# A change to a kernel

A Trainium2 kernel in raw Bass. Each change is traced through the code before it is run; then its result is given, and at the end why.

## The inputs

From the reference program:

~~~python
kernel_name = 'mk_gnn_preln_d4_gnn_r8_570dd1'
~~~

The reference program's inputs, by name, type and shape:

~~~text
x: float32 [6250, 64]
src: int32 [206250]
dst: int32 [206250]
edge_attr_32: float32 [206250, 32]
edge_attr_64: float32 [206250, 64]
L0_gnn_beta: float32 [1]
L1_gnn_eps: float32 [1]
L1_gnn_W1: float32 [64, 128]
L1_gnn_b1: float32 [128]
L1_gnn_gamma1: float32 [128]
L1_gnn_beta1: float32 [128]
L1_gnn_W2: float32 [128, 64]
L1_gnn_b2: float32 [64]
L1_gnn_gamma2: float32 [64]
L1_gnn_beta2: float32 [64]
L2_gnn_W_e: float32 [160, 64]
L2_gnn_b_e: float32 [64]
L2_gnn_W_v: float32 [128, 64]
L2_gnn_b_v: float32 [64]
~~~

## The kernel

This version passes the check below. Parts that the changes do not touch are left out, as marked.

~~~python
import numpy as np
import concourse.bass as bass
from concourse import mybir
from contextlib import ExitStack
F32 = mybir.dt.float32
I32 = mybir.dt.int32
I16 = mybir.dt.int16
F16 = mybir.dt.float16
ALU = mybir.AluOpType
ACT = mybir.ActivationFunctionType
AX = mybir.AxisListType
N, E, D = 6250, 206250, 64
D_EDGE = 32
P = 128
NT = -(-N // P)
NPAD = P * NT
NROWS = NPAD + P
G = 14
C = -(-E // (P * G))
PART = 8
NS = 4
GROUPS = C // NS
T = C * G
EC = G * P
W = 64
NO_NODE = 16384
MAX_PASSES = N // W + 1
BIG = 1.0e30
LN_EPS = BN_EPS = 1e-5
ROW0 = D + 2
ST0 = 2 * D + 3
S_DEN, S_MAX, S_EA, S_DEG = D, D + 1, D + 2, 2 * D + 2
NQ = -(-NPAD // 512)
PAIRS = T // 2
CP = G // 2
PW = 12
PH = PW // 2
CR = 4
CU = 4
CW = W + PW
NB = 224
# ... lines 42 to 48 stand in the diff
    with ctx:
        def sb(name, shape, dt=F32):
            return ctx.enter_context(nc.sbuf_tensor(name, shape, dt))
        def ps(name, shape):
            return ctx.enter_context(nc.psum_tensor(name, shape, F32))
        def sem(name):
            return ctx.enter_context(nc.semaphore(name))
        def dram(name, shape, dt=F32):
            return nc.dram_tensor(name, shape, dt, kind="Internal").ap()
        h0_rows = dram("h0_rows", (NPAD, ROW0))
        h_rows = [dram(f"h_rows{i}", (NPAD, D)) for i in range(3)]
        win_rows = [dram(f"win_rows{i}", (NROWS, D)) for i in range(2)]
        state0 = dram("state0", (NROWS, ST0))
        sums = [dram(f"sums{i}", (NROWS, D)) for i in range(3)]
        span_d = dram("span_d", (C, 2))
        rel_rows = dram("rel_rows", (C, EC), I16)
        pair_d = dram("pair_d", (2, PAIRS))
        edge_counts = dram("edge_counts", (P, NROWS * NT), F16)
        x = sb("x", [P, NT, D])
        h = sb("h", [P, NT, D])
        h_flat = h[:, :, :].rearrange("p t f -> p (t f)")
        tmp = sb("tmp", [P, NT, D])
        arena = sb("arena", [P, NT * ST0])
        state = arena[:, :].rearrange("p (t f) -> p t f", f=ST0)
        cat = arena[:, 0:NT * 2 * D].rearrange("p (t f) -> p t f", f=2 * D)
        y1t = arena[:, 0:NPAD]
        hT = sb("hT", [P, NPAD])
        ident = sb("ident", [P, P])
        halves = sb("halves", [P, D])
        dense = sb("dense", [1, 1], I32)
        tests = sb("tests", [1, 8])
        col = sb("col", [P, 8, NT])
        w1_sb = sb("w1_sb", [D, 2 * D])
        w2_sb = sb("w2_sb", [2 * D, D])
        wsd_sb = sb("wsd_sb", [D + 1, 2 * D])
        wv_sb = sb("wv_sb", [2 * D, D])
        bv_sb = sb("bv_sb", [P, D])
        par = sb("par", [P, 8])
        bn1 = sb("bn1", [P, NQ, 6])
        bna = sb("bna", [P, 8])
        src_sb = sb("src_sb", [P, T + (NS - 1) * G], I32)
        dcol = sb("dcol", [P, T])
        iota_row = sb("iota_row", [P, 2, W])
        iota_col = sb("iota_col", [P, 2])
        base0 = sb("base0", [1, C], I32)
        base = sb("base", [1, C], I32)
        spans = sb("spans", [P, C, 2])
        stat = sb("stat", [P, 8])
        stat2 = sb("stat2", [P, 2 * CP])
        passes = sb("passes", [1, 2], I32)
        idx = sb("idx", [P, NS, G], I32)
        g = sb("g", [P, NS, G, ROW0])
# ... lines 101 to 106 stand in the diff
        drow = sb("drow", [W, 2, EC], I16)
        ea = sb("ea", [P, 2, G, D + 1])
        win = sb("win", [W + D_EDGE, 2, D])
        sc = sb("sc", [P, 2, 4, G])
        st_in = sb("st_in", [W, ST0])
        st_out = sb("st_out", [W, ST0])
        mrg = sb("mrg", [W, 2, 8])
        rel16 = weighted[:, :, :].rearrange("p g w -> p (g w)").bitcast(I16)[:, 0:EC]
        key, key_next, src_row = hT[:, 0:T], hT[:, T:2 * T], hT[:, 2 * T:3 * T]
        pair_min, pair_max = h_flat[:, 0:PAIRS + 2], h_flat[0:1, PAIRS + 2:2 * PAIRS + 2]
        offset = h_flat[0:1, 2 * PAIRS + 2:3 * PAIRS + 2].bitcast(I32)
        quotient, dst, place = (edge_space[:, i * T:(i + 1) * T] for i in range(3))
        iota_wide, offset_f = edge_space[:, 3 * T:3 * T + PW * NT], edge_space[0:1, 3 * T + 600:3 * T + 600 + PAIRS]
        one16 = tmp[:, :, :].rearrange("p t f -> p (t f)").bitcast(F16)
# ... lines 121 to 131 stand in the diff
                  for space in (arena[:, 0:NB * NT // 2], edge_space[:, 0:NB * NT // 2])]
        ps_x = ps("ps_x", [P, 16, W])
        ps_t = ps("ps_t", [P, 16, P])
        ps_ab = ps("ps_ab", [P, 2, 512])
        ps_a, ps_b = ps_ab[:, 0, :], ps_ab[:, 1, :]
        turned = ps_t[:, :, :].rearrange("p a b -> p (a b)")[:, 0:G * W].rearrange("p (g w) -> p g w", w=W)
        pair_banks = [ps_t[:, 0:8, :].rearrange("p (b x) c -> p b (x c)", b=2),
                      ps_t[:, 8:16, :].rearrange("p (b x) c -> p b (x c)", b=2),
                      ps_x[:, :, :].rearrange("p (b x) c -> p b (x c)", b=2), ps_ab[:, :, :]]
        banks = [ps_t[:, 4 * i:4 * i + 4, :].rearrange("p a b -> p (a b)") for i in range(4)]
        def iota_rows():
            return iota_row[:, 1, :].rearrange("p (o w) -> p o w", o=1).to_broadcast([P, G, W])
        def per_edge(a):
            return a.rearrange("p (g o) -> p g o", o=1).to_broadcast([P, G, W])
        def per_node(a):
            return a.rearrange("p (t o) -> p t o", o=1).to_broadcast([P, NT, D])
        def node_rows(table, width):
            return table[0:NPAD, 0:width].rearrange("(p t) f -> p t f", t=NT)
        s_load = sem("s_load")
        s_vec = sem("s_vec")
        s_act = sem("s_act")
        s_pool = sem("s_pool")
        s_pe = sem("s_pe")
        s_store = sem("s_store")
        s_spans = sem("s_spans")
        s_pairs = sem("s_pairs")
        s_tail = sem("s_tail")
        c_made, c_counted, c_copied = sem("c_made"), sem("c_counted"), sem("c_copied")
        c_stored = sem("c_stored")
        d_loaded = [sem("d_loaded0"), sem("d_loaded1")]
        d_split, d_parts, d_product, d_copied = sem("d_split"), sem("d_parts"), sem("d_product"), sem("d_copied")
        d_rows, d_added = sem("d_rows"), sem("d_added")
        d_fetched, d_gathered = sem("d_fetched"), sem("d_gathered")
        counts = {}
        def bump(which, ins, by=1):
            ins.then_inc(which, by)
            counts[which.name] = counts.get(which.name, 0) + by
            return counts.get(which.name, 0)
        def at(which):
            return counts.get(which.name, 0)
        def link(eng, ins):
            eng.wait_ge(s_vec, bump(s_vec, ins))
        with nc.Block() as block:
            @block.sync
            def _(sp):
                def load(dst, src):
                    bump(s_load, sp.dma_start(dst, src), 16)
                load(x[:, :, :], x_in.rearrange("(p t) f -> p t f", t=NT))
                load(src_sb[:, 0:T], src_c)
                load(arena[:, 0:T].bitcast(I32), dst_c)
                load(hT[0:C, 0:EC].bitcast(I32), dst_r)
                with nc.allow_non_contiguous_dma("a value per partition"):
                    load(par[:, 0:1], b1.rearrange("(p o) -> p o", o=1))
                    load(par[:, 1:2], gamma1.rearrange("(p o) -> p o", o=1))
# ... lines 186 to 212 left out
            def _(dve):
                dve.memset(ea[:, :, :, D:D + 1], 1.0)
                dve.memset(wsd_sb[D:D + 1, 0:D], 0.0)
                dve.memset(src_sb[:, T:T + (NS - 1) * G], 0)
                link(dve, dve.memset(tmp[:, :, :], 0.0))
                dve.wait_ge(s_load, at(s_load))
        with nc.Block() as block:
            @block.vector
            def _(dve):
                dst, dstf, real = hT[0:C, 0:EC].bitcast(I32), hT[0:C, 2048:2048 + EC], hT[0:C, 4096:4096 + EC]
                link(dve, dve.tensor_copy(dstf, dst))
                link(dve, dve.tensor_reduce(stat[0:C, 0:1], dstf, AX.X, ALU.min))
                link(dve, dve.tensor_scalar(real, dstf, float(N), None, ALU.is_lt))
                link(dve, dve.tensor_tensor(real, dstf, real, ALU.mult))
                link(dve, dve.tensor_reduce(stat[0:C, 2:3], real, AX.X, ALU.max))
                link(dve, dve.tensor_tensor(stat[0:C, 1:2], stat[0:C, 2:3], stat[0:C, 0:1], ALU.subtract))
                counts["spans known"] = at(s_vec)
                link(dve, dve.tensor_scalar(rel16[0:C, :], dstf, stat[0:C, 0:1], None, ALU.subtract))
                counts["rows relative"] = at(s_vec)
                pairs = [v.rearrange("c (q e) -> c q e", q=CP) for v in (dstf, real)]
                link(dve, dve.tensor_reduce(stat2[0:C, 0:CP], pairs[0], AX.X, ALU.min))
                link(dve, dve.tensor_scalar(stat2[0:C, 0:CP], stat2[0:C, 0:CP], float(N), None, ALU.min))
                link(dve, dve.tensor_reduce(stat2[0:C, CP:2 * CP], pairs[1], AX.X, ALU.max))
# ... lines 236 to 243 left out
                link(dve, dve.tensor_copy(dcol[:, 0:T], arena[:, 0:T].bitcast(I32)))
                link(dve, dve.tensor_tensor(
                    dcol[:, 0:T].rearrange("p (c g) -> p c g", g=G),
                    dcol[:, 0:T].rearrange("p (c g) -> p c g", g=G),
                    spans[:, :, 0:1].to_broadcast([P, C, G]), ALU.subtract))
            @block.sync
            def _(sp):
                sp.wait_ge(s_vec, counts["spans known"])
                sp.dma_start(span_d, stat[0:C, 0:2]).then_inc(s_store, 16)
                sp.wait_ge(s_store, 16)
                sp.dma_start(spans[:, :, :], span_d.rearrange("(o c) f -> o c f", o=1)
                             .to_broadcast([P, C, 2])).then_inc(s_spans, 16)
                sp.wait_ge(s_vec, counts["rows relative"])
                sp.dma_start(rel_rows[0:C, :], rel16[0:C, :]).then_inc(s_store, 16)
                sp.wait_ge(s_vec, counts["pairs known"])
                for i in range(2):
                    sp.dma_start(pair_d[i:i + 1, :].rearrange("o (c q) -> (o c) q", q=CP),
                                 stat2[0:C, i * CP:(i + 1) * CP]).then_inc(s_store, 16)
                sp.wait_ge(s_store, 64)
                counts[s_store.name] = 64
                sp.dma_start(pair_min[:, 0:PAIRS], pair_d[0:1, :].to_broadcast([P, PAIRS])).then_inc(s_pairs, 16)
# ... lines 265 to 270 left out
        with nc.Block() as block:
# ... lines 272 to 278 left out
            def _(sp):
# ... lines 280 to 285 left out
                sp.dma_start(edge_counts[:, N * NT:NPAD * NT],
                             onehot[:, :, :, :].rearrange("p s g w -> p (s g w)").bitcast(F16)
# ... lines 288 to 294 left out
        def layernorm_relu():
            mean, var = col[:, 0, :], col[:, 1, :]
            squares = hT[:, 0:NT * D].rearrange("p (t f) -> p t f", f=D)
# ... lines 298 to 315 left out
        def transpose_nodes(rows, width, to):
            first, done = at(s_pe), at(s_vec)
            by_node = to.rearrange("f (p t) -> f t p", t=NT)
            starts = list(range(0, NT, 4))
            with nc.Block() as block:
                @block.tensor
                def _(pe):
                    for n, t0 in enumerate(starts):
                        if n >= 2:
                            pe.wait_ge(s_vec, done + n - 1)
                        for t in range(t0, min(t0 + 4, NT)):
                            last = pe.transpose(banks[n % 2][0:width, (t - t0) * P:(t - t0 + 1) * P],
                                                rows[:, t, :], ident[:, :])
                        bump(s_pe, last)
# ... lines 330 to 338 left out
        def project(weights, rows_in, to, bias, gamma, shift, width, stats):
            pe0, act0 = at(s_pe), at(s_act)
            mv, scale = bna[0:width, 0:2], bna[0:width, 2:3]
            with nc.Block() as block:
# ... lines 343 to 351 left out
                def _(act):
                    for q in range(NQ):
                        n = min(512, NPAD - 512 * q)
                        act.wait_ge(s_pe, pe0 + q + 1)
                        bump(s_act, act.activation(to[:, 512 * q:512 * q + n], banks[q % 2][0:width, 0:n],
                                                   ACT.Identity, bias=bias))
                @block.vector
                def _(dve):
                    for q in range(NQ):
                        n = min(512, N - 512 * q)
                        dve.wait_ge(s_act, act0 + q + 1)
                        link(dve, dve.bn_stats(stats[0:width, q, :], to[:, 512 * q:512 * q + n]))
# ... lines 364 to 366 left out
            with nc.Block() as block:
# ... lines 368 to 376 left out
                def _(act):
                    bump(s_act, act.activation(scale, scale, ACT.Sqrt))
                    act.wait_ge(s_vec, counts["affine"])
                    bump(s_act, act.activation(to, to, ACT.Relu, scale=scale, bias=bna[0:width, 4:5]))
# ... lines 381 to 394 left out
        e = {name: sem("e_" + name) for name in (
# ... lines 396 to 398 left out
            "state", "new_top", "pair", "scales", "scaled", "merged", "stored")}
# ... lines 400 to 403 left out
        def start_counts(eng, *names):
            for name in names:
                eng.sem_inc(e[name], START[name])
# ... lines 407 to 420 left out
        def over_windows(one_pass):
            start_windows()
            n = nc.values_load(passes[0:1, 1:2], min_val=1, max_val=MAX_PASSES)
# ... lines 424 to 431 left out
        def gather_chunks(pool, table, width):
            with pool.Fori(0, GROUPS) as i:
                for j in range(NS):
# ... lines 435 to 437 left out
                    pool.sem_inc(e["gathering"], 1)
                    for t in range(G):
                        pool.indirect_dma_start(
                            g[:, j, t, 0:width], None, table,
                            bass.IndirectOffsetOnAxis(ap=idx[:, j, t:t + 1], axis=0)
# ... lines 443 to 445 left out
        def take_sources(dve, k, j):
            dve.wait_ge(e["summed"], done("summed", k - NS))
            dve.tensor_copy(idx[:, j, :], src_sb[:, bass.ds(k * G, G)]).then_inc(e["idx"], 1)
        def window_of(eng, k):
            return eng.value_load(base[0:1, bass.ds(k, 1)], min_val=0, max_val=N)
        def attention_pass():
            def loads(i, j):
                return i * (NS * 8) + j // 2 * 16 + 16
            def over_chunks(eng, step):
                with eng.Fori(0, GROUPS - 1) as i:
                    for j in range(NS):
                        step(i, j, True)
                for j in range(NS):
                    step(GROUPS - 1, j, j < NS - 1)
            with nc.Block() as block:
# ... lines 461 to 464 left out
                def _(sp):
                    def load_destinations(k, s):
                        sp.wait_ge(e["hot"], done("hot", k - 2))
                        sp.sem_inc(e["loading"], 1)
                        sp.dma_start(drow[:, s, :], rel_rows[bass.ds(k, 1), :]
                                     .to_broadcast([W, EC])).then_inc(e[f"rel{s}"], 16)
                    def load_window(k, s):
                        window = window_of(sp, k)
                        sp.wait_ge(e["dst"], done("dst", k - 2))
                        sp.sem_inc(e["loading"], 1)
                        sp.dma_start(win[0:W, s, :], win_rows[0][bass.ds(window, W), :]
                                     ).then_inc(e[f"win{s}"], 16)
                    def load_attributes(k, s):
                        sp.wait_ge(e["attr_summed"], done("attr_summed", k - 2))
                        sp.sem_inc(e["loading"], 1)
                        sp.dma_start(ea[:, s, :, 0:D], ea64_c[bass.ds(k, 1), :, :, :]
                                     .rearrange("o p g f -> (o p) g f")).then_inc(e[f"attr{s}"], 16)
                    def step(i, j, more):
                        k, s = i * NS + j, j % 2
                        rows = state0[bass.ds(window_of(sp, k), W), :]
# ... lines 485 to 491 left out
                        sp.sem_inc(e["loading"], 1)
                        sp.dma_start(rows, st_out[:, :]).then_inc(e["stored"], 16)
                        sp.wait_ge(e["stored"], k * 16 + 16)
                        sp.sem_inc(e["loading"], 1)
# ... lines 496 to 501 left out
                    over_chunks(sp, step)
                @block.tensor
                def _(pe):
                    start_counts(pe, "dst", "summed", "attr_summed", "turned")
                    def spread_rows(i, j):
# ... lines 507 to 510 left out
                        for t in range(G):
                            last = pe.matmul(ps_x[:, t, :], lhs[0:W, s, t * P:(t + 1) * P],
                                             win[0:W, s, :], start=True, stop=True)
                        last.then_inc(e["dst"], 1)
                    def spread_scores(i, j):
# ... lines 516 to 518 left out
                        pe.sem_inc(e["spreading"], 1)
                        for t in range(G):
                            last = pe.transpose(ps_t[0:W, t, :], sc[:, s, 0, t:t + 1].to_broadcast([P, W]),
                                                ident[:, :])
                            if t + 1 in (PART, G):
                                last.then_inc(e["spread"], 1)
                    def step(i, j, more):
                        k, s = i * NS + j, j % 2
                        for t in range(G):
                            if t in (0, PART):
                                pe.wait_ge(e["p"], k * 2 + (1 if t == 0 else 2))
                                pe.sem_inc(e["turning"], 1)
                            last = pe.transpose(turned[:, t, :], off_window[:, s, t * P:(t + 1) * P],
                                                ident[0:W, 0:W])
                        last.then_inc(e["turned"], 1)
# ... lines 534 to 537 left out
                        for t in range(G):
                            last = pe.matmul(ps_a[0:W, 0:D + 1], weighted[:, t, :], g[:, j, t, 0:D + 1],
                                             start=(t == 0), stop=(t == G - 1))
                        last.then_inc(e["summed"], 1)
# ... lines 542 to 545 left out
                        for t in range(G):
                            last = pe.matmul(ps_b[0:W, 0:D + 1], onehot[:, s, t, :], ea[:, s, t, :],
                                             start=(t == 0), stop=(t == G - 1))
                        last.then_inc(e["attr_summed"], 1)
                    spread_rows(0, 0)
                    spread_scores(0, 0)
                    over_chunks(pe, step)
                @block.vector
                def _(dve):
                    start_counts(dve, "hot", "merged", "score", "product")
                    def one_hots(i, j):
# ... lines 557 to 559 left out
                        dve.tensor_scalar(lhs[0:W, s, :], drow[:, s, :], iota_col[0:W, 1:2], None,
                                          ALU.is_equal)
# ... lines 562 to 576 left out
                    def maxima(i, j):
                        k, s = i * NS + j, j % 2
                        for n, (t0, t1) in enumerate(((0, PART), (PART, G))):
                            part = off_window[:, s, t0 * P:t1 * P].rearrange("w (g p) -> w g p", p=P)
# ... lines 581 to 583 left out
                            dve.sem_inc(e["reducing"], 1)
                            dve.tensor_tensor_reduce(
                                out=part, in0=ps_t[0:W, t0:t1, :], in1=part, scale=1.0,
# ... lines 587 to 592 left out
                    def step(i, j, more):
# ... lines 594 to 596 left out
                        dve.tensor_tensor(onehot[:, s, :, :], per_edge(dcol[:, bass.ds(k * G, G)]),
                                          iota_rows(), ALU.is_equal).then_inc(e["columns"], 1)
# ... lines 599 to 608 left out
                        dve.tensor_tensor(mrg[:, s, 3:4], mrg[:, s, 0:1], mrg[:, s, 1:2],
                                          ALU.subtract).then_inc(e["pair"], 1)
# ... lines 611 to 629 left out
                    over_chunks(dve, step)
                @block.scalar
                def _(act):
                    start_counts(act, "weighted")
                    with act.Fori(0, GROUPS) as i:
                        for j in range(NS):
                            k, s = i * NS + j, j % 2
                            act.wait_ge(e["minus_top"], k + 1)
                            for t0, t1 in ((0, PART), (PART, G)):
                                part = off_window[:, s, t0 * P:t1 * P]
                                act.activation(part, part, ACT.Exp, bias=mrg[:, s, 6:7]).then_inc(e["p"], 1)
# ... lines 641 to 643 left out
                            act.wait_ge(e["pair"], k + 1)
                            act.activation(mrg[:, s, 4:6], mrg[:, s, 2:4], ACT.Exp).then_inc(e["scales"], 1)
        def is_dense(eng):
            return eng.value_load(dense[0:1, 0:1], min_val=0, max_val=1)
        def sum_pass(table, total):
            with nc.Block() as block:
# ... lines 650 to 654 left out
                def _(pe):
                    with pe.If(is_dense(pe) == 0):
                        start_counts(pe, "summed")
                        with pe.Fori(0, GROUPS) as i:
                            for j in range(NS):
# ... lines 660 to 663 left out
                                for t in range(G):
                                    last = pe.matmul(ps_a[0:W, 0:D], onehot[:, j % 2, t, :], g[:, j, t, 0:D],
                                                     start=(t == 0), stop=(t == G - 1))
                                last.then_inc(e["summed"], 1)
                @block.vector
                def _(dve):
                    with dve.If(is_dense(dve) == 0):
# ... lines 671 to 673 left out
                        with dve.Fori(0, GROUPS) as i:
                            for j in range(NS):
# ... lines 676 to 678 left out
                                dve.tensor_tensor(onehot[:, j % 2, :, :], per_edge(dcol[:, bass.ds(k * G, G)]),
                                                  iota_rows(), ALU.is_equal).then_inc(e["hot"], 1)
# ... lines 681 to 690 left out
        def add_window(act, total, k):
            rows = total[bass.ds(window_of(act, k), W), :]
# ... lines 693 to 696 left out
        def message_pass():
            with nc.Block() as block:
# ... lines 699 to 702 left out
                def _(sp):
                    with sp.Fori(0, GROUPS) as i:
                        for j in range(NS):
# ... lines 706 to 708 left out
                            sp.sem_inc(e["loading"], 1)
                            sp.dma_start(drow[:, j % 2, :], rel_rows[bass.ds(k, 1), :]
                                         .to_broadcast([W, EC])).then_inc(e[f"rel{j % 2}"], 16)
                            sp.wait_ge(e["dst"], done("dst", k - 2))
                            sp.sem_inc(e["loading"], 1)
                            sp.dma_start(lhs[W:W + D_EDGE, j % 2, :], ea32_t[:, bass.ds(k * EC, EC)]
                                         ).then_inc(e[f"attr{j % 2}"], 16)
                            sp.dma_start(win[0:W, j % 2, :], win_rows[1][bass.ds(window, W), :]
                                         ).then_inc(e[f"win{j % 2}"], 16)
                @block.tensor
                def _(pe):
                    start_counts(pe, "dst", "summed")
                    with pe.Fori(0, GROUPS) as i:
                        for j in range(NS):
                            k = i * NS + j
                            pe.wait_ge(e["hot"], done("hot", k))
                            pe.wait_ge(e[f"attr{j % 2}"], i * (NS * 8) + j // 2 * 16 + 16)
                            pe.wait_ge(e[f"win{j % 2}"], i * (NS * 8) + j // 2 * 16 + 16)
                            pe.wait_ge(e["score"], done("score", k - 1))
                            for t in range(G):
                                last = pe.matmul(ps_x[:, t, :], lhs[:, j % 2, t * P:(t + 1) * P],
                                                 win[:, j % 2, :], start=True, stop=True)
                            last.then_inc(e["dst"], 1)
                            pe.wait_ge(e["p"], k + 1)
                            pe.wait_ge(e["merged"], done("merged", k - 1))
                            for t in range(G):
                                last = pe.matmul(ps_a[0:W, 0:D], onehot[:, j % 2, t, :], weighted[:, t, :],
                                                 start=(t == 0), stop=(t == G - 1))
                            last.then_inc(e["summed"], 1)
                @block.vector
                def _(dve):
                    start_counts(dve, "hot", "merged", "score")
                    for k in range(NS - 1):
                        take_sources(dve, k, k)
                    with dve.Fori(0, GROUPS) as i:
                        for j in range(NS):
                            k = i * NS + j
                            take_sources(dve, k + (NS - 1), (j + NS - 1) % NS)
                            dve.wait_ge(e["summed"], done("summed", k - 1))
                            dve.tensor_tensor(onehot[:, j % 2, :, :], per_edge(dcol[:, bass.ds(k * G, G)]),
                                              iota_rows(), ALU.is_equal)
                            dve.wait_ge(e[f"rel{j % 2}"], i * (NS * 8) + j // 2 * 16 + 16)
                            dve.tensor_scalar(lhs[0:W, j % 2, :], drow[:, j % 2, :], iota_col[0:W, 1:2], None,
                                              ALU.is_equal).then_inc(e["hot"], 1)
                            dve.wait_ge(e[f"rows{j}"], i * (16 * G) + 16 * G)
                            dve.wait_ge(e["dst"], done("dst", k))
                            dve.tensor_tensor(weighted[:, :, :], g[:, j, :, 0:D], ps_x[:, 0:G, :],
                                              ALU.add).then_inc(e["score"], 1)
                            dve.wait_ge(e["state"], k * 16 + 16)
                            dve.wait_ge(e["summed"], done("summed", k))
                            dve.tensor_tensor(st_out[:, 0:D], st_in[:, 0:D], ps_a[0:W, 0:D],
                                              ALU.add).then_inc(e["merged"], 1)
                @block.scalar
                def _(act):
                    with act.Fori(0, GROUPS) as i:
                        for j in range(NS):
                            k = i * NS + j
                            rows = sums[1][bass.ds(window_of(act, k), W), :]
                            act.dma_start(st_in[:, 0:D], rows).then_inc(e["state"], 16)
                            act.wait_ge(e["score"], done("score", k))
                            act.activation(weighted[:, :, :], weighted[:, :, :], ACT.Relu
                                           ).then_inc(e["p"], 1)
# ... lines 771 to 776 stand in the diff
                pool.iota(iota_wide, pattern=[[1, PW * NT]], base=0, channel_multiplier=0,
                          allow_small_or_imprecise_dtypes=True).then_inc(s_pool, 1)
            @block.vector
            def _(dve):
                first, second, third = pair_min[:, 0:PAIRS], pair_min[:, 1:PAIRS + 1], pair_min[:, 2:PAIRS + 2]
                link(dve, dve.memset(pair_min[:, PAIRS:PAIRS + 2], float(N)))
                def test(place, left, right, most):
                    n = left.shape[-1]
                    link(dve, dve.tensor_tensor(offset_f[:, 0:n], left, right, ALU.subtract))
                    link(dve, dve.tensor_reduce(tests[:, place:place + 1], offset_f[:, 0:n], AX.X, ALU.max))
                    link(dve, dve.tensor_scalar(tests[:, place:place + 1], tests[:, place:place + 1],
                                                float(most), None, ALU.subtract))
                test(0, second[0:1, :], first[0:1, :], PW)
                test(1, pair_max, first[0:1, :], PW - 1)
                test(2, pair_max, second[0:1, :], 0)
                test(3, pair_max, third[0:1, :], -1)
                chunk_ends = pair_min[0:1, CP:PAIRS + 1:CP]
                test(4, chunk_ends, pair_min[0:1, 0:PAIRS:CP], W)
                link(dve, dve.tensor_copy(tests[:, 5:6], first[0:1, 0:1]))
                link(dve, dve.tensor_reduce(tests[:, 6:7], tests[:, 0:6], AX.X, ALU.max))
                link(dve, dve.tensor_scalar(tests[:, 6:7], tests[:, 6:7], 0.0, None, ALU.is_le))
                link(dve, dve.tensor_copy(dense[:, :], tests[:, 6:7]))
                link(dve, dve.tensor_tensor(
                    offset_f.rearrange("o (c q) -> o c q", q=CP),
                    first[0:1, :].rearrange("o (c q) -> o c q", q=CP),
                    spans[0:1, :, 0:1].to_broadcast([1, C, CP]), ALU.subtract))
                link(dve, dve.tensor_scalar(offset_f, offset_f, 0.0, float(W), ALU.max, ALU.min))
                link(dve, dve.tensor_copy(offset, offset_f))
                whole = quotient.bitcast(I32)
                link(dve, dve.tensor_copy(key, src_sb[:, 0:T]))
                link(dve, dve.tensor_scalar(src_row, key, 1.0 / NT, None, ALU.mult))
                link(dve, dve.tensor_copy(whole, src_row))
                link(dve, dve.tensor_copy(src_row, whole))
                link(dve, dve.scalar_tensor_tensor(key, src_row, -float(NT), key, ALU.mult, ALU.add))
                for wrong, step in ((ALU.is_lt, -1.0), (ALU.is_ge, 1.0)):
                    link(dve, dve.tensor_scalar(key_next, key, 0.0 if step < 0 else float(NT), step,
                                                wrong, ALU.mult))
                    link(dve, dve.tensor_tensor(src_row, src_row, key_next, ALU.add))
                    link(dve, dve.scalar_tensor_tensor(key, key_next, -float(NT), key, ALU.mult, ALU.add))
                link(dve, dve.tensor_tensor(
                    dst.rearrange("p (c g) -> p c g", g=G), dcol[:, :].rearrange("p (c g) -> p c g", g=G),
                    spans[:, :, 0:1].to_broadcast([P, C, G]), ALU.add))
                for to, mins in ((key_next, second), (key, first)):
                    link(dve, dve.tensor_tensor(
                        place.rearrange("p (q s) -> p q s", s=2), dst.rearrange("p (q s) -> p q s", s=2),
                        mins.rearrange("p (q o) -> p q o", o=1).to_broadcast([P, PAIRS, 2]), ALU.subtract))
                    link(dve, dve.scalar_tensor_tensor(to, place, float(NT), key, ALU.mult, ALU.add))
                link(dve, dve.tensor_copy(src_row16[:, 0:T], src_row))
                link(dve, dve.tensor_scalar(key_next16[:, 0:T], key_next, 2000.0, -2000.0, ALU.min, ALU.max))
                dve.wait_ge(s_pool, 5)
                link(dve, dve.tensor_copy(iota16, iota_wide))
                link(dve, dve.scalar_tensor_tensor(halves[:, :], ident[:, D:2 * D], 1.0 / SPLIT, ident[:, 0:D],
                                                   ALU.mult, ALU.add))
# ... lines 830 to 841 stand in the diff
                def tile_hots(to, keys, first):
                    n = to.shape[1]
                    dve.tensor_tensor(to, iota_tiles[:, first:first + n, :],
                                      keys.rearrange("p (o g) -> p o g", o=1).to_broadcast([P, n, G]),
                                      ALU.is_equal)
                def source_hots(v, start, first):
# ... lines 848 to 905 stand in the diff
            def _(sp):
                with sp.Fori(0, C // CU) as i:
# ... lines 908 to 918 stand in the diff
                def _(sp):
                    with sp.If(is_dense(sp) == 1):
                        for s in range(2):
                            sp.dma_start(blocks[s].rearrange("p w a -> p (w a)"),
                                         edge_counts[:, s * NB * NT:(s + 1) * NB * NT]
                                         ).then_inc(d_loaded[s], 16)
        def sum_neighbours(table, total):
            blocks_done, rows_done, added_done = at(d_product), at(d_rows), at(d_added)
            copied0, parts0, split0 = at(d_copied), at(d_parts), at(d_split)
            loads0, fetched0 = at(d_loaded[0]), at(d_fetched)
            n_blocks = NPAD // NB
            sums_rows = arena[:, 0:NT * D].rearrange("p (t f) -> p t f", f=D)
            low = hT[:, 0:NT * D].rearrange("p (t f) -> p t f", f=D)
            by_node = hT[:, :].rearrange("f (p t) -> f t p", t=NT)
            starts = list(range(0, NT, 8))
            with nc.Block() as block:
                @block.sync
                def _(sp):
                    with sp.If(is_dense(sp) == 1):
                        with sp.Fori(0, n_blocks // 2 - 1) as i:
                            for s in range(2):
                                sp.wait_ge(d_product, i * 2 + (blocks_done + s + 1))
                                sp.sem_inc(d_fetched, 1)
                                sp.dma_start(blocks[s].rearrange("p w a -> p (w a)"),
                                             edge_counts[:, bass.ds(i * (2 * NB * NT) + (s + 2) * NB * NT,
                                                                    NB * NT)]
                                             ).then_inc(d_loaded[s], 16)
                @block.vector
                def _(dve):
                    with dve.If(is_dense(dve) == 1):
                        dve.tensor_copy(parts[:, :, 0:D], h[:, :, :]).then_inc(d_split, 1)
                        dve.wait_ge(d_split, split0 + 1)
                        dve.tensor_tensor(low, h[:, :, :], parts[:, :, 0:D], ALU.subtract).then_inc(d_split, 1)
                        dve.wait_ge(d_split, split0 + 2)
                        dve.tensor_scalar(parts[:, :, D:2 * D], low, SPLIT, None, ALU.mult).then_inc(d_split, 1)
                        dve.wait_ge(d_split, split0 + 3)
                        dve.sem_inc(d_parts, 1)
                        with dve.Fori(0, n_blocks // 2) as i:
                            for s in range(2):
                                dve.wait_ge(d_product, i * 2 + (blocks_done + s + 1))
                                dve.tensor_copy(hT[:, bass.ds(i * (2 * NB) + s * NB, NB)],
                                                banks[s][:, 0:NB]).then_inc(d_copied, 1)
                @block.tensor
                def _(pe):
                    with pe.If(is_dense(pe) == 1):
                        pe.wait_ge(d_parts, parts0 + 1)
                        with pe.Fori(0, n_blocks // 2) as i:
                            for s in range(2):
                                pe.wait_ge(d_loaded[s], i * 16 + (loads0 + 16))
                                pe.wait_ge(d_copied, i * 2 + (copied0 + s + 1))
                                for a in range(NT):
                                    last = pe.matmul(banks[s][:, 0:NB], parts[:, a, :], blocks[s][:, :, a],
                                                     start=(a == 0), stop=(a == NT - 1))
                                last.then_inc(d_product, 1)
                @block.scalar
                def _(act):
                    with act.If(is_dense(act) == 1):
                        act.sem_inc(d_copied, 2)
# ... lines 977 to 979 left out
            with nc.Block() as block:
                @block.tensor
                def _(pe):
                    with pe.If(is_dense(pe) == 1):
                        for n, t0 in enumerate(starts):
                            if n >= 2:
                                pe.wait_ge(d_added, added_done + n - 1)
                            for t in range(t0, min(t0 + 8, NT)):
                                last = pe.matmul(banks[n % 2][:, (t - t0) * D:(t - t0 + 1) * D],
                                                 by_node[:, t, :], halves[:, :], start=True, stop=True)
                            last.then_inc(d_rows, 1)
# ... lines 991 to 1055 left out
        transpose_nodes(tmp, D, hT[0:D, :])
        project(w1_sb[:, :], hT[0:D, :], y1t, par[:, 0:1], par[:, 1:2], par[:, 2:3], P, bn1)
        project(w2_sb[:, :], y1t, hT[0:D, :], par[0:D, 3:4], par[0:D, 4:5], par[0:D, 5:6], D, bn1)
        with nc.Block() as block:
            pe0, vec0 = at(s_pe), at(s_vec)
            by_node = hT[0:D, :].rearrange("f (p t) -> f t p", t=NT)
            starts = list(range(0, NT, 8))
            @block.tensor
            def _(pe):
                for n, t0 in enumerate(starts):
                    if n >= 2:
                        pe.wait_ge(s_vec, vec0 + n - 1)
                    for t in range(t0, min(t0 + 8, NT)):
                        last = pe.transpose(banks[n % 2][:, (t - t0) * D:(t - t0 + 1) * D], by_node[:, t, :],
                                            ident[0:D, 0:D])
                    bump(s_pe, last)
# ... lines 1072 to 1081 left out
        transpose_nodes(h, D, hT[0:D, :])
        with nc.Block() as block:
            pe0, vec0 = at(s_pe), at(s_vec)
            hT_nodes = hT[0:D + 1, :].rearrange("f (p t) -> f t p", t=NT)
            pq = arena[:, 0:NT * 2 * D].rearrange("p (t f) -> p t f", f=2 * D)
            starts = list(range(0, NT, 4))
            @block.tensor
            def _(pe):
                pe.wait_ge(s_vec, vec0 + 1)
                for n, t0 in enumerate(starts):
                    if n >= 2:
                        pe.wait_ge(s_vec, vec0 + n)
                    for t in range(t0, min(t0 + 4, NT)):
                        last = pe.matmul(banks[n % 2][:, (t - t0) * P:(t - t0 + 1) * P], hT_nodes[:, t, :],
                                         wsd_sb[:, :], start=True, stop=True)
                    bump(s_pe, last)
            @block.vector
            def _(dve):
                bump(s_vec, dve.memset(hT[D:D + 1, :], 1.0))
# ... lines 1101 to 1114 left out
        transpose_nodes(cat, 2 * D, hT[:, :])
        with nc.Block() as block:
            pe0, vec0 = at(s_pe), at(s_vec)
            cat_nodes = hT[:, :].rearrange("f (p t) -> f t p", t=NT)
            starts = list(range(0, NT, 8))
            @block.tensor
            def _(pe):
                for n, t0 in enumerate(starts):
                    if n >= 2:
                        pe.wait_ge(s_vec, vec0 + n - 1)
                    for t in range(t0, min(t0 + 8, NT)):
                        last = pe.matmul(banks[n % 2][:, (t - t0) * D:(t - t0 + 1) * D], cat_nodes[:, t, :],
                                         wv_sb[:, :], start=True, stop=True)
                    bump(s_pe, last)
# ... lines 1129 to 1162 left out
def lay_out(inputs):
    a = {k: np.ascontiguousarray(v) for k, v in inputs.items()}
    pad = T * P - E
# ... lines 1166 to 1168 left out
    arrays = {
        "x_in": np.concatenate([a["x"], np.zeros((NPAD - N, D), np.float32)]),
        "src_c": edges(a["src"].astype(np.int32)).reshape(T, P).T,
        "dst_c": dst.reshape(T, P).T,
        "dst_r": dst.reshape(C, EC),
        "ea32_t": edges(a["edge_attr_32"]).T,
        "ea64_c": edges(a["edge_attr_64"]).reshape(C, G, P, D).transpose(0, 2, 1, 3),
# ... lines 1176 to 1181 left out
~~~

## The check

Each version is built for the chip and then run in the instruction-level simulator with its race detector on. The run must end, and the outputs must be finite and agree with the reference within bounds. A version can fail by a data race, a semaphore race, a deadlock, NaN or inf, wrong values, a read of memory that it has not written, or a refusal by the build. The simulator fills memory that was never written with NaN and refuses most reads of bytes that still belong to an earlier tile.

## Change 1, to the kernel above

~~~diff
--- before.py
+++ after.py
@@ -42,7 +42,7 @@
 SPLIT = 2.0 ** 11
 assert C % NS == 0 and NS % 2 == 0 and N + W <= NROWS and G % 2 == 0 and NPAD % (2 * NB) == 0
 assert PART < G
-assert C % CU == 0 and CU * CP % CR == 0 and CU % 2 == 0 and CR + 3 <= CP
+assert C % CU == 0 and CU * CP % CR == 0 and CU % 2 == 0
 def gnn_layers(nc, x_in, src_c, dst_c, dst_r, ea32_t, ea64_c, beta, eps, w1, b1, gamma1, beta1,
                w2, b2, gamma2, beta2, w_e, b_e, w_v, b_v, out):
     ctx = ExitStack()
@@ -101,6 +101,7 @@
         onehot = sb("onehot", [P, 2, G, W])
         weighted = sb("weighted", [P, G, W])
         product = sb("product", [P, G, W])
+        hot_src = sb("hot_src", [P, CU, P, G], F16)
         edge_space = sb("edge_space", [P, 4 * EC])
         lhs = edge_space[0:W + D_EDGE, 0:2 * EC].rearrange("w (s e) -> w s e", s=2)
         off_window = edge_space[0:W, 2 * EC:4 * EC].rearrange("w (s e) -> w s e", s=2)
@@ -121,11 +122,13 @@
         iota16 = one16[:, 0:PW * NT]
         hot_dst = one16[:, 600:600 + 2 * CR * PW * NT].rearrange("p (s n) -> p s n", s=2 * CR)
         iota_tiles = edge_space[:, 0:P * G // 2].bitcast(F16).rearrange("p (n g) -> p n g", g=G)
-        hot_next = edge_space[:, T:T + NT * G].bitcast(F16).rearrange("p (s n g) -> p s n g", s=2, g=G)
-        hot_src = arena[:, 3840:3840 + P * G].bitcast(F16).rearrange("p (s n g) -> p s n g", s=2, g=G)
-        src_row16 = hT[:, 3 * T:3 * T + PAIRS + CP].bitcast(F16)
-        key_next16 = edge_space[:, 6300:6300 + PAIRS + CP].bitcast(F16)
-        chunk_counts = [arena[:, i * 1920:i * 1920 + CW * NT // 2].bitcast(F16) for i in range(2)]
+        hot_next = edge_space[:, 3000:3000 + CU * NT * G // 2].bitcast(F16) \
+            .rearrange("p (s n g) -> p s n g", s=CU, g=G)
+        src_row16 = hT[:, 3 * T:3 * T + PAIRS + 2 * CP].bitcast(F16)
+        key_next16 = edge_space[:, 6300:6300 + PAIRS + 2 * CP].bitcast(F16)
+        chunk_counts = [space.bitcast(F16) for space in
+                        [arena[:, i * 1920:i * 1920 + CW * NT // 2] for i in range(CU - 1)]
+                        + [edge_space[:, 1000:1000 + CW * NT // 2]]]
         parts = g[:, :, :, :].rearrange("p s g f -> p (s g f)").bitcast(F16)[:, 0:NT * 2 * D] \
             .rearrange("p (t f) -> p t f", f=2 * D)
         blocks = [space.bitcast(F16).rearrange("p (w a) -> p w a", a=NT)
@@ -771,6 +774,10 @@
                             act.wait_ge(e["merged"], done("merged", k))
                             act.dma_start(rows, st_out[:, 0:D]).then_inc(e["stored"], 16)
                             act.wait_ge(e["stored"], k * 16 + 16)
+        def chunk_of(u):
+            return u // (2 * CP) * 2 + u % 2
+        def pair_of(u):
+            return u % (2 * CP) // 2
         with nc.Block() as block:
             @block.gpsimd
             def _(pool):
@@ -830,12 +837,13 @@
         with nc.Block() as block:
             @block.vector
             def _(dve):
-                link(dve, dve.memset(arena[:, 0:3840 + 2 * CP * P], 0.0))
-                link(dve, dve.memset(edge_space[:, T:T + NT * G], 0.0))
+                link(dve, dve.memset(arena[:, 0:1920 * (CU - 1)], 0.0))
+                link(dve, dve.memset(edge_space[:, 1000:6000], 0.0))
                 link(dve, dve.tensor_copy(iota_tiles, iota16[:, 0:P].rearrange("p (n o) -> p n o", o=1)
                                           .to_broadcast([P, P, G])))
-                link(dve, dve.memset(src_row16[:, T:T + G], -1.0))
-                link(dve, dve.memset(key_next16[:, T:T + G], -1.0))
+                link(dve, dve.memset(hot_src[:, CU - 1, :, :], 0.0))
+                link(dve, dve.memset(src_row16[:, T:T + 2 * G], -1.0))
+                link(dve, dve.memset(key_next16[:, T:T + 2 * G], -1.0))
         with nc.Block() as block:
             @block.vector
             def _(dve):
@@ -848,58 +856,60 @@
                     tile_hots(hot_src[:, v, first:first + P // 2, :], src_row16[:, bass.ds(start, G)], first)
                 def next_hots(v, start):
                     tile_hots(hot_next[:, v, :, :], key_next16[:, bass.ds(start, G)], 0)
-                source_hots(0, 0, 0)
-                source_hots(0, 0, P // 2)
-                next_hots(0, 0)
+                for v in range(2):
+                    source_hots(v, v * G, 0)
+                    source_hots(v, v * G, P // 2)
+                    next_hots(v, v * G)
                 with dve.Fori(0, C // CU) as i:
                     for u in range(CU * CP):
-                        q = i * (CU * CP) + u
-                        dve.wait_ge(c_counted, q + 1)
-                        v, start = (u // CP + 1) % 2, (i * CU + u // CP + 1) * G
-                        if u % CP == CR:
-                            source_hots(v, start, 0)
-                        elif u % CP == CR + 1:
-                            source_hots(v, start, P // 2)
-                        elif u % CP == CR + 2:
-                            next_hots(v, start)
+                        dve.wait_ge(c_counted, i * (CU * CP) + (u + 1))
+                        if u % 2 == 1 and u % (2 * CP) > 2:
+                            step, part = divmod((u % (2 * CP) - 3) // 2, 3)
+                            ahead = u // (2 * CP) * 2 + 2 + step
+                            start = (i * CU + ahead) * G
+                            if part < 2:
+                                source_hots(ahead % CU, start, part * (P // 2))
+                            else:
+                                next_hots(ahead % CU, start)
+                        tile = i * (CU * G) + (chunk_of(u) * G + pair_of(u) * 2)
                         for s in range(2):
                             last = dve.tensor_scalar(hot_dst[:, 2 * (u % CR) + s, :], iota16,
-                                                     key[:, bass.ds(q * 2 + s, 1)], None, ALU.is_equal)
+                                                     key[:, bass.ds(tile + s, 1)], None, ALU.is_equal)
                         last.then_inc(c_made, 1)
             @block.tensor
             def _(pe):
                 pe.sem_inc(c_counted, CR)
                 with pe.Fori(0, C // CU) as i:
                     for u in range(CU * CP):
-                        q = i * (CU * CP) + u
+                        r, c, pair = i * (CU * CP) + u, chunk_of(u), pair_of(u)
                         to = pair_banks[u % CR]
-                        pe.wait_ge(c_made, q + 1)
-                        pe.wait_ge(c_copied, q + 1)
+                        pe.wait_ge(c_made, r + 1)
+                        pe.wait_ge(c_copied, r + 1)
                         for s in range(2):
                             for b in range(2):
-                                last = pe.matmul(to[:, b, 0:PH * NT], hot_src[:, u // CP % 2, :, 2 * (u % CP) + s],
+                                last = pe.matmul(to[:, b, 0:PH * NT], hot_src[:, c, :, 2 * pair + s],
                                                  hot_dst[:, 2 * (u % CR) + s, b * PH * NT:(b + 1) * PH * NT],
                                                  start=(s == 0), stop=(s == 1))
                             if s == 0:
-                                v = (u - 1) % (CU * CP)
-                                for t in (2 * (v % CP), 2 * (v % CP) + 1):
-                                    pe.matmul(to[:, 0, 0:NT], hot_src[:, v // CP % 2, :, t],
-                                              hot_next[:, v // CP % 2, :, t], start=False, stop=False)
+                                before = (c * CP + pair - 1) % (CU * CP)
+                                for t in range(2 * (before % CP), 2 * (before % CP) + 2):
+                                    pe.matmul(to[:, 0, 0:NT], hot_src[:, before // CP, :, t],
+                                              hot_next[:, before // CP, :, t], start=False, stop=False)
                         last.then_inc(c_counted, 1)
             @block.scalar
             def _(act):
                 act.sem_inc(c_copied, CR)
-                act.sem_inc(c_stored, 32)
+                act.sem_inc(c_stored, 16 * CU)
                 with act.Fori(0, C // CU) as i:
                     for u in range(CU * CP):
-                        q = i * (CU * CP) + u
-                        if u % CP == 0:
-                            act.wait_ge(c_stored, (i * CU + u // CP) * 16 + 16)
-                        start = act.value_load(offset[0:1, bass.ds(q, 1)], min_val=0, max_val=W)
-                        act.wait_ge(c_copied, q + CR)
-                        act.wait_ge(c_counted, q + (CR + 1))
+                        r, c, pair = i * (CU * CP) + u, chunk_of(u), pair_of(u)
+                        if pair == 0:
+                            act.wait_ge(c_stored, i * (CU * 16) + (c * 16 + 16))
+                        start = act.value_load(offset[0:1, bass.ds(i * (CU * CP) + (c * CP + pair), 1)], min_val=0, max_val=W)
+                        act.wait_ge(c_copied, r + (CR - 1))
+                        act.wait_ge(c_counted, r + (CR + 1))
                         act.activation(
-                            chunk_counts[u // CP % 2][:, bass.ds(start * NT, PW * NT)]
+                            chunk_counts[c][:, bass.ds(start * NT, PW * NT)]
                             .rearrange("p (b n) -> p b n", b=2),
                             pair_banks[u % CR][:, :, 0:PH * NT], ACT.Copy).then_inc(c_copied, 1)
             @block.sync
@@ -908,11 +918,12 @@
                     for u in range(CU):
                         c = i * CU + u
                         window = sp.value_load(base0[0:1, bass.ds(c, 1)], min_val=0, max_val=N)
-                        sp.wait_ge(c_copied, c * CP + (CP + CR))
-                        sp.wait_ge(c_stored, c * 16 + 32)
+                        last = u // 2 * (2 * CP) + 2 * CP - 2 + u % 2
+                        sp.wait_ge(c_copied, i * (CU * CP) + (last + 1 + CR))
+                        sp.wait_ge(c_stored, c * 16 + 16 * CU)
                         sp.dma_start(edge_counts[:, bass.ds(window * NT, W * NT)],
-                                     chunk_counts[u % 2][:, 0:W * NT]).then_inc(c_stored, 16)
-                sp.wait_ge(c_stored, C * 16 + 32)
+                                     chunk_counts[u][:, 0:W * NT]).then_inc(c_stored, 16)
+                sp.wait_ge(c_stored, C * 16 + 16 * CU)
         def load_first_counts():
             with nc.Block() as block:
                 @block.sync
~~~

### Trace

**Step 1. Hunks in order.**
1. The assert `CR + 3 <= CP` is dropped.
2. A new SBUF tensor `hot_src` [P, CU, P, G] in F16 is added.
3. `hot_next` moves to `edge_space[:, 3000:...]` with CU slots. `src_row16` and `key_next16` lengthen. `chunk_counts` becomes four buffers, three in `arena` and one in `edge_space`.
4. `chunk_of` and `pair_of` are defined.
5. Memsets follow the new layout, including slot CU-1 of `hot_src`.
6. The DVE, PE and ACT loops run two chunks interleaved. The ACT wait on `c_copied` falls from `q + CR` to `r + (CR - 1)`, and `c_stored` starts at `16 * CU`.
7. The store loop on sync gets new wait values.

**Step 2. Constants and space.** NT=49, C=116, T=1624, CP=7, PAIRS=812, PW*NT=588, CW*NT=3724. C/CU=29 trips of 28 steps, and 28%4=0, so `u % CR` equals r%4. The dropped assert only bounded the old prefetch schedule.

`hot_src` adds 4*128*14*2=14336 bytes per partition. The large tensors are: x, h, tmp 37632; arena 25676; hT 25088; edge_space 28672; g 14784; onehot 7168; weighted and product 7168; drow 7168; ea 7280; src_sb and dcol 13160. With `hot_src` these make 188132. The small tensors add about 9.3 KB, for about 197440 in all. The Trainium skill's SBUF page gives about 208 KiB usable (212992), so some 15 KB remain and the tensor fits.

**Step 3. Do the new views overlap or overrun?** One chunk buffer is 3724/2=1862 words.
- `arena`: buffers at 0, 1920 and 3840, the last ending at 5702 of 6419.
- `edge_space`: `iota_tiles` 0:896, chunk buffer 3 at 1000:2862, `hot_next` 3000:4372 (4*49*14/2=1372), `key_next16` 6300:7126 of 7168.
- `src_row16` is hT 4872:5698 of 6272. `key` occupies 0:1624.

No two of these overlap.

The wider `memset(edge_space[:, 1000:6000], 0.0)` covers old `iota_wide` (4872:5460) and part of `offset_f` (5472:6284). Both were consumed in the preceding block, by `tensor_copy(iota16, iota_wide)` and `tensor_copy(offset, offset_f)`. `offset` lives in `h_flat`, and `key_next16` starts above 6000, so both survive.

**Step 4. Are all bytes written before they are read?** Chunk buffers lie in `arena[:, 0:5760]` and `edge_space[:, 1000:6000]`, both zeroed. At the first u=0, PE takes `before = (0 - 1) % 28 = 27`, meaning `hot_src[:, 3, :, 12..13]` and `hot_next[:, 3]`. The first is zeroed by `memset(hot_src[:, CU - 1, :, :], 0.0)`, the second by the edge_space memset. Slots 0 and 1 are built before the loop. Slots 2 and 3 are first read as a current chunk at u=14 and u=15. All first reads are covered.

**Step 5. Does the order visit the right pairs?** u=0,1,2,3 give (chunk, pair) (0,0),(1,0),(0,1),(1,1); u=12,13 give (0,6),(1,6); u=14 gives (2,0); u=27 gives (3,6). Each of the 28 occurs once. The key index is `i*56 + chunk*14 + pair*2`, and the offset index is `i*28 + c*7 + pair`, both the original pair number. At u=1, `before`=6, which is chunk 0 pair 6. At u=14 it is 13 and at u=15 it is 20. Those are the true predecessors.

**Step 6. Does DVE overwrite a slot PE still reads?** `c_counted` starts at 4, so the wait for r+1 proves groups through r-4 finished. The skill's TensorE page says matmuls complete in program order. Prefetch fires at u%14 = 3,5,7 (step 0) and 9,11,13 (step 1).
- Slot 2 at u=3: groups through -1 are done. Its last old reader is u=26 of the previous trip, group -2.
- Slot 3 at u=9: groups through 5 are done. Its last readers are group -1 and u=0 through `before`.
- Slot 0 at u=17: groups through 13 are done. Its last reader is u=12.
- Slot 1 at u=23: groups through 19 are done. Its last reader is u=14 through `before`.

`hot_next` is rewritten later still, at u=7,13,21,27, with the same readers; slot 1's last reader is u=14. The margin at u=3 is one group, and it holds.

Readiness: chunk 2 is built at u=3,5,7 and PE reads it at u=14 after `pe.wait_ge(c_made, r + 1)`. That increment follows the prefetches on DVE's FIFO queue. Chunk 3 is complete at u=13, before u=15. Next chunks 0 and 1 are complete at u=21 and 27, before the next trip.

Last trip, i=28: starts are (112+4)*14=1624 and 1638, ending at 1652=T+2G. That is the view's length, and the memsets fill it with -1.

**Step 7. PSUM and `hot_dst`.** PE waits `c_copied >= r + 1`. With 4 preset, copies through r-4 are done, so bank pair r%4 is free. ACT waits `c_counted >= r + 5`, so group r is done. `hot_dst` slots are protected by the same r-4 bound on DVE. Accumulation still opens each bank with s=0, then adds the predecessor with `start=False`. No bank is shared by two live users.

**Step 8. Does the weaker ACT wait lose the copy order?** Copies within one chunk overlap on purpose, and the later pair must win. `act.wait_ge(c_copied, r + (CR - 1))` proves copies through r-2 are done. Copy r-1 could still be in flight. Its chunk differs on every transition: 0/1 alternating, 13 to 14 is 1 to 2, 2/3 alternating, 27 to 0 is 3 to 0. The largest write, start 64, ends at element 3136+588=3724, inside its own buffer. The copy r-2, on the same chunk, is proven done, which settles the order.

**Step 9. Stores.** Sync computes `last` = 12, 13, 26, 27 for u=0..3 and waits `c_copied >= i*28 + last + 5`, so every copy of that chunk is done. `c_stored >= c*16 + 64` means all earlier stores landed: one DMA is in flight and partial counts cannot satisfy a wait early. Overlapping `edge_counts` windows stay in chunk order.

Reuse: ACT at pair 0 waits `64i + 16c + 16`, which is 64 + 16(4i+c-3), so the store of global chunk 4i+c-4 is done. At i=0, c=0 the wait is 16 against 64 preset.

Could this cycle? u=1 needs only the previous trip's chunk 1 store, which needs copies through 13 of that trip; u=15 needs chunk 3, copies through 27. All are earlier work, so no cycle exists. The final wait 116*16+64 matches all stores.

**Step 10. Stale counts.** Buffers are reused every four chunks. Rows beyond a chunk's last pair are overwritten by the next chunk's store, because the pair-gap test bounds consecutive bases by PW. After the last chunk only rows from N upward can be stale, and they are finite.

**Step 11. Weighing.** The riskiest access is the ACT copy with one predecessor outstanding. It is closed by `u // (2 * CP) * 2 + u % 2`, which puts neighbours in different buffers. The narrow prefetch at u=3 is closed by its `c_counted` wait. No fault was found in the printed lines, so the forecast is that the version passes.

Verdict before the run: it passes the check (chance of passing: 88 in 100).

### Result

The version passed the check.

## Why change 1 passed

A near version failed with a data race:

~~~text
RaceCondition: Single-core race (core 0)
WRITE(hot_src) without proper synchronization with prior op READ(hot_src) which is PE instruction #74, but this WRITE is only synchronized with PE instructions through #72.
Prior Instruction I-1051 :  PE Matmult out=[dt.float32@ps_t_set+512:[[2048, 128], [1, 294]]] in=[dt.float16@tmp_set+894:[[6272, 128], [1, 294]], dt.float16@hot_src_set+12:[[7168, 128], [14, 128]]] start_tensor_calc=True stop_tensor_calc=False tile_size=(128, 128) tile_position=(0, 0) 
[cut]
~~~

From that version to this one:

~~~diff
--- before.py
+++ after.py
@@ -864,9 +864,10 @@
                     for u in range(CU * CP):
                         dve.wait_ge(c_counted, i * (CU * CP) + (u + 1))
-                        if u % 2 == 1 and u % (2 * CP) < 12:
-                            ahead = u // (2 * CP) * 2 + 2 + u % (2 * CP) // 6
+                        if u % 2 == 1 and u % (2 * CP) > 2:
+                            step, part = divmod((u % (2 * CP) - 3) // 2, 3)
+                            ahead = u // (2 * CP) * 2 + 2 + step
                             start = (i * CU + ahead) * G
-                            if u % 6 < 4:
-                                source_hots(ahead % CU, start, u % 6 // 2 * (P // 2))
+                            if part < 2:
+                                source_hots(ahead % CU, start, part * (P // 2))
                             else:
                                 next_hots(ahead % CU, start)
~~~

The place that could most easily have broken is the prefetch into `hot_src`, because a slot must not be rewritten while PE still reads it. DVE's `dve.wait_ge(c_counted, i * (CU * CP) + (u + 1))`, with `pe.sem_inc(c_counted, CR)`, proves groups only through r-4. The rule comes from the code and its counts: a slot's last reader must be at least four groups earlier.

Chunk 0's last pair is u=12. This version's `u % 2 == 1 and u % (2 * CP) > 2` makes u=17 the first rewrite of slot 0, with groups through 13 proven. Slot 2 is rewritten at u=3, where group -1 is proven and its last reader is group -2.

The near version's `u % (2 * CP) < 12` also fired at remainder 1. At u=15 it computed `ahead` = 4 and wrote slot 0, with groups through 11 proven. A group has six matmuls, so 12 groups end at #72, and #74 is u=12, s=0, b=1. The operands agree: `hot_src_set+12` is slot 0, pair 6, and `tmp_set+894` is 600 + 294. The message does not print the write, so u=15 is likely the writer, and the count fits it. At u=1 the near version was short for slot 2 as well: group -3 proven, reader at -2 (not run).

On a chip. No chip run of this version is shown, and a pass in the simulator leaves that open.

The trace in hindsight. The forecast was right. Step 6 decided it: it lists each slot's last reader against r-4 and finds the one-group margin at u=3. That margin is also the one at u=17, where group 13 is proven and u=12 reads last. Step 8's "on the same chunk" does not hold at pair 0 (u=0, 1, 14, 15), where copy r-2 belongs to another chunk and the new chunk has no earlier copy to order. The byte total (188132), the view bounds, the -1 padding to 1652 and the `c_stored` arithmetic recount as stated. Step 10 leans on the printed `test(0, ...)` and the N sentinel, not on a left-out line. The pass settles, in the simulator, the doubts over the weaker ACT wait, the u=3 margin and the space.

To carry over. When chunks are interleaved and slots are refilled ahead, list each slot's last reader (including predecessor reads) and compare it with the newest group that the refill's own wait proves finished, at every refill step and across the trip boundary.
